# A change to a kernel

A Trainium2 kernel in raw Bass. Each change is traced through the code before it is run; then its result is given, and at the end why.

## The inputs

From the reference program:

~~~python
kernel_name = 'mk_early_fusion_d2_tok_img256_r4_02622d'
~~~

The reference program's inputs, by name, type and shape:

~~~text
x: float32 [8, 3, 64, 64]
txt: float32 [8, 77, 64]
L0_tok_ln1_g: float32 [192]
L0_tok_ln1_b: float32 [192]
L0_tok_W1: float32 [192, 64]
L0_tok_b1: float32 [64]
L0_tok_ln2_g: float32 [64]
L0_tok_ln2_b: float32 [64]
L0_tok_Wp1: float32 [64, 64]
L0_tok_bp1: float32 [64]
L0_tok_lnp_g: float32 [64]
L0_tok_lnp_b: float32 [64]
L0_tok_Wp2: float32 [64, 64]
L0_tok_bp2: float32 [64]
L0_attn_ln_g: float32 [64]
L0_attn_ln_b: float32 [64]
L0_attn_w_qkv: float32 [64, 768]
L0_attn_w_out: float32 [256, 64]
L0_attn_b_out: float32 [64]
L0_attn_res_kernel: float32 [8, 1, 33, 1]
L0_ffn_Wr: float32 [64, 8]
L0_ffn_br: float32 [8]
L0_ffn_ln_g: float32 [8, 64]
L0_ffn_ln_b: float32 [8, 64]
L0_ffn_W1: float32 [8, 64, 256]
L0_ffn_b1: float32 [8, 256]
L0_ffn_W2: float32 [8, 256, 64]
L0_ffn_b2: float32 [8, 64]
L1_attn_e: float32 [4, 512, 64]
L1_attn_p: float32 [512, 64]
L1_attn_ln_scale: float32 [64]
L1_attn_W_q: float32 [8, 64, 64]
L1_attn_W_k: float32 [8, 64, 64]
L1_attn_W_v: float32 [8, 64, 64]
L1_attn_W_o: float32 [64, 512]
L1_attn_gamma: float32 [1, 8, 1, 1]
L1_ffn_sW1: float32 [64, 64]
L1_ffn_sb1: float32 [64]
L1_ffn_sW2: float32 [64, 128]
L1_ffn_sb2: float32 [128]
L1_ffn_sW3: float32 [128, 64]
L1_ffn_sb3: float32 [64]
L1_ffn_eW1: float32 [4, 64, 128]
L1_ffn_eb1: float32 [4, 128]
L1_ffn_eW2: float32 [4, 128, 64]
L1_ffn_eb2: float32 [4, 64]
L1_ffn_eW3: float32 [4, 64, 64]
L1_ffn_eb3: float32 [4, 64]
L1_ffn_gW: float32 [64, 4]
L1_ffn_gb: float32 [4]
~~~

## The kernel

This version passes the check below. Parts that the changes do not touch are left out, as marked.

~~~python
from contextlib import ExitStack
import numpy as np
import concourse.bass as bass
from concourse import mybir
F32 = mybir.dt.float32
F32R = mybir.dt.float32r
ALU = mybir.AluOpType
ACT = mybir.ActivationFunctionType
AX = mybir.AxisListType
B = 8
D = 64
NI = 64
# ... lines 13 to 19 left out
NL = LM - ZL + 1
# ... lines 21 to 25 left out
DH = 32
# ... lines 27 to 33 left out
SW = NL + DH
ITERS = 6
# ... lines 36 to 85 left out
LOOP2 = ["f_x", "f_xw", "f_as", "f_pq", "f_pk", "f_v", "f_s3", "f_s1", "f_t3", "f_w", "f_t1", "f_q", "f_ka", "f_kd",
         "f_vu", "f_m3", "f_nm3", "f_mm1", "f_sub1", "f_e3", "f_e1", "f_p3", "f_z3", "f_r3", "f_w0", "f_z1", "f_e10",
         "f_p1", "f_pt", "f_m0", "f_y0", "f_m1", "f_m2", "f_sa", "f_n", "f_td", "f_st", "f_u", "f_o", "f_oo", "f_out",
# ... lines 89 to 92 left out
def program(nc, xpatch, txt, w1, ln1, vec, mat, wide, const, out):
    with ExitStack() as ctx:
# ... lines 95 to 102 left out
            done = [sems.pop(name) for name in list(sems) if name != "loaded"]
            nc.clear_and_free_semaphores(done)
            nc.all_engine_barrier()
        PS = ctx.enter_context(nc.psum_tensor("PS", [128, 8, 512], F32))
# ... lines 107 to 135 left out
        s_load = sem("loaded")
# ... lines 137 to 146 left out
        def atb(name, i, o, n, k):
            return i * (2 * n) + (o * n + k + 1 + FREE.get(name, 0))
# ... lines 149 to 156 left out
        def need(eng, *waits):
            for name, value in waits:
                eng.wait_ge(sem(name), value)
            eng.wait_ge(s_load, 16)
# ... lines 161 to 265 left out
        S = ExitStack()
# ... lines 267 to 469 left out
        S = ExitStack()
# ... lines 471 to 475 left out
        AS = ts("AS", [KP, 2, H, SW])
# ... lines 477 to 485 left out
        ST = ts("ST", [KP, H, SW])
        SA = ts("SA", [NL, H, SW])
        NN = ts("NN", [KP, H, SW])
        TD = ts("TD", [NL, H, SW])
# ... lines 490 to 606 left out
        HALVES = 2 * ITERS
        TAPS_AT = (0, 3, 2, 2, 1, 1, 1, 1, 0, 4, 0, 2)
        assert sum(TAPS_AT) == HALO + 1
        heads4 = lambda x: x.rearrange("p (g n) -> p g n", g=4)
        SMALL = slice(NL, SW)
        with nc.Block() as block:
            @block.sync
            def _(sp):
                started(sp, LOOP2)
                sp.sem_inc(sem("f_started"), 1)
            @block.tensor
            def _(pe):
                def front(i, o, k):
                    a = o % 2
                    if k == 0:
                        need(pe, ("f_x", atb("f_x", i, o, 1, 1)), ("f_pt", atb("f_pt", i, o, 3, 0)))
                        for j in range(4):
                            last = nc.tensor.matmul(PS[:, j // 2, (j % 2) * UL:(j % 2 + 1) * UL],
                                                    MA[0:KP, W_QKV + j * 128:W_QKV + (j + 1) * 128],
                                                    XS[:, :], start=True, stop=True)
                            if j % 2:
                                last.then_inc(sem("f_pk" if j == 3 else "f_pq"), 1)
                    elif k == 1:
                        need(pe, ("f_x", atb("f_x", i, o, 1, 1)))
                        for t in range(2):
                            last = nc.tensor.matmul(PS[0:UT, 2, t * 256:(t + 1) * 256], XS[:, t * UT:(t + 1) * UT],
                                                    MA[0:KP, W_QKV + 512:W_QKV + 768], start=True, stop=True)
                        last.then_inc(sem("f_v"), 1)
                    elif k in (2, 3):
                        for u in (2 * k - 4, 2 * k - 3):
                            if u == 0:
                                need(pe, ("f_q", atb("f_q", i, o, 1, 1)), ("f_ka", atb("f_ka", i, o, 1, 1)),
                                     ("f_kd", atb("f_kd", i, o, 1, 1)))
                            elif u == 2:
                                need(pe, ("f_vu", atb("f_vu", i, o, 1, 1)))
                            elif u == 3:
                                need(pe, ("f_e3", atb("f_e3", i, o, 4, 1)))
                            nc.tensor.matmul(PS[0:KP, u % 3, 0:2 * U].rearrange("p (g n) -> p g n", g=2),
                                             QM[:, u // 2, U:UL], KM[:, u // 2, u % 2 * 2:u % 2 * 2 + 2, 0:U],
                                             start=True, stop=True).then_inc(sem("f_s3"), 1)
                    elif k in (4, 5):
                        for u in (2 * k - 8, 2 * k - 7):
                            if u < 3:
                                need(pe, ("f_e3", atb("f_e3", i, o, 4, u + 2)))
                            else:
                                need(pe, ("f_sub1", atb("f_sub1", i, o, 4, 1)))
                            nc.tensor.matmul(PS[0:UT, (u + 1) % 3, 0:4 * KP].rearrange("p (g n) -> p g n", g=4),
                                             QM[:, u // 2, u % 2 * UT:(u % 2 + 1) * UT], KM[:, u // 2, :, U:UL],
                                             start=True, stop=True).then_inc(sem("f_s1"), 1)
                    elif k in (6, 7):
                        for u in (2 * k - 12, 2 * k - 11):
                            if u < 3:
                                need(pe, ("f_sub1", atb("f_sub1", i, o, 4, u + 2)))
                            else:
                                need(pe, ("f_p3", atb("f_p3", i, o, 4, 1)))
                            for g in range(2):
                                for t in range(2):
                                    c = (2 * g + t) * KP
                                    last = nc.tensor.transpose(PS[0:UT, (u + 2) % 3, c:c + KP],
                                                               E3[:, 2 * u + g, t * UT:(t + 1) * UT], ident[0:KP, 0:KP])
                            last.then_inc(sem("f_t3"), 1)
                    elif k == 8:
                        need(pe, ("f_p3", atb("f_p3", i, o, 4, 4)))
                        for h in range(H):
                            for t in range(2):
                                last = nc.tensor.matmul(PS[0:NL, 0, h * DH:(h + 1) * DH], P3[:, h, t, 0:NL],
                                                        VU[:, t, h * DH:(h + 1) * DH], start=t == 0, stop=t == 1)
                        last.then_inc(sem("f_w"), 1)
                    elif k in (10, 11):
                        for u in ((0, 1) if k == 10 else (2,)):
                            if u == 0:
                                need(pe, ("f_p1", atb("f_p1", i, o, 1, 1)))
                            elif u == 2:
                                need(pe, ("f_w0", atb("f_w0", i, o, 1, 1)))
                            for h in range(3 * u, min(3 * u + 3, H)):
                                for t in range(2):
                                    c = h % 3 * U + t * UT
                                    last = nc.tensor.transpose(PS[0:NL, (u + 1) % 3, c:c + KP], P1[:, 2 * h + t, :],
                                                               ident[0:KP, 0:KP])
                            last.then_inc(sem("f_t1"), 1)
                def taps(j0, j1):
                    for j in range(j0, j1):
                        c = j % 2 * D
                        nc.tensor.matmul(PS[c:c + D, 3, 0:NP], TAP[:, j, :], XW[:, 2 * j:2 * j + NP],
                                         start=j < 2, stop=j == HALO - 1, skip_group_check=True)
                def start(i, o):
# ... lines 693 to 698 stand in the diff
                        last.then_inc(sem("f_m0"), 1)
                def body(i, o, ahead):
                    j = 0
                    for it in range(ITERS):
                        for n in range(2):
                            for q in range(2):
                                c0 = NL if n and it == ITERS - 1 else 0
                                if n:
                                    need(pe, ("f_n", atb("f_n", i, o, HALVES, 2 * it + q + 1)))
                                elif it:
                                    need(pe, ("f_st", atb("f_st", i, o, HALVES, 2 * it - 1 + q)))
                                else:
# ... lines 711 to 717 stand in the diff
                            if ahead:
                                front(i, o + 1, k)
                            if TAPS_AT[k]:
                                if j == 0:
                                    need(pe, ("f_xw", atb("f_xw", i, o, 1, 1)), ("f_res", atb("f_res", i, o, 1, 0)))
                                taps(j, j + TAPS_AT[k])
                                j += TAPS_AT[k]
                    if ahead:
                        start(i, o + 1)
                    need(pe, ("f_u", atb("f_u", i, o, 1, 1)), ("f_pt", atb("f_pt", i, o, 3, 3)))
                    for h in range(H):
                        r, hh = h % 4, h // 4
                        last = nc.tensor.matmul(PS[32 * r:32 * r + 32, 6, hh * U:(hh + 1) * U], UU[:, h, :], PT[:, o, h, :],
                                                start=True, stop=True)
                    last.then_inc(sem("f_o"), 1)
                    need(pe, ("f_oo", atb("f_oo", i, o, 1, 1)))
                    for t in range(2):
                        wo = WI[:, X_WO + t * D:X_WO + (t + 1) * D]
                        nc.tensor.matmul(PS[0:D, 3, 0:COPIES * NI], wo,
                                         OO[:, t, 0:NI].unsqueeze(1).broadcast_to([128, COPIES, NI]),
                                         start=False, stop=False, skip_group_check=True)
                        last = nc.tensor.matmul(PS[0:D, 3, COPIES * NI:N], wo, OO[:, t, NI:NI + NX],
                                                start=False, stop=t == 1, skip_group_check=True)
                    last.then_inc(sem("f_out"), 1)
                pe.wait_ge(sem("f_started"), 1)
                for k in range(HALVES):
                    front(0, 0, k)
                start(0, 0)
                batches(pe, body)
            @block.scalar
            def _(act):
                def front(i, o, k):
                    a = o % 2
                    if k == 0:
                        need(act, ("f_pq", atb("f_pq", i, o, 1, 1)))
                        nc.scalar.copy(QM[:, :, :], PS[:, 0, 0:2 * UL].rearrange("p (j n) -> p j n", j=2)
                                       ).then_inc(sem("f_q"), 1)
                        need(act, ("f_pk", atb("f_pk", i, o, 1, 1)))
                        for r in (2, 3):
                            rows = slice(32 * r, 32 * r + 32)
                            last = nc.scalar.copy(KM[rows, :, r, :], PS[rows, 1, 0:2 * UL].rearrange("p (j n) -> p j n", j=2))
                        last.then_inc(sem("f_ka"), 1)
                    elif k in (2, 3):
                        for u in (2 * k - 4, 2 * k - 3):
                            need(act, ("f_nm3", atb("f_nm3", i, o, 4, u + 1)))
                            for g in range(2):
                                h = 2 * u + g
                                last = nc.scalar.activation(E3[0:NL, h, :], PS[0:NL, u % 3, g * U:(g + 1) * U], ACT.Exp,
                                                            scale=SC, bias=M3[:, h:h + 1], accum_out=Z3[:, 1, h:h + 1])
                            last.then_inc(sem("f_e3"), 1)
                    elif k in (6, 7):
                        if k == 6:
                            need(act, ("f_sub1", atb("f_sub1", i, o, 4, 4)))
                            nc.scalar.activation(E1_[:, :, :, :], E1_[:, :, :, :], ACT.Exp, scale=SC).then_inc(sem("f_e1"), 1)
                        for u in (2 * k - 12, 2 * k - 11):
                            need(act, ("f_t3", atb("f_t3", i, o, 4, u + 1)))
                            nc.scalar.copy(P3[0:UT, 2 * u:2 * u + 2, :, :].rearrange("p g t n -> p (g t n)"),
                                           PS[0:UT, (u + 2) % 3, 0:4 * KP]).then_inc(sem("f_p3"), 1)
                    elif k in (10, 11):
                        for u in ((0, 1) if k == 10 else (2,)):
                            need(act, ("f_t1", atb("f_t1", i, o, 3, u + 1)))
                            n = min(3, H - 3 * u)
                            nc.scalar.copy(PT[0:NL, a, 3 * u:3 * u + n, :].rearrange("p g n -> p (g n)"),
                                           PS[0:NL, (u + 1) % 3, 0:n * U]).then_inc(sem("f_pt"), 1)
                def body(i, o, ahead):
                    for q in range(2):
                        need(act, ("f_m0", atb("f_m0", i, o, 2, q + 1)))
                        both = heads4(PS[0:NL, 4 + q, 0:4 * SW])
                        nc.scalar.mul(ST[0:NL, 4 * q:4 * q + 4, 0:NL], both[:, :, 0:NL], RCK[:, 0:1])
                        nc.scalar.copy(ST[0:NL, 4 * q:4 * q + 4, SMALL], both[:, :, SMALL]).then_inc(sem("f_y0"), 1)
                    for it in range(ITERS):
                        c0 = NL if it == ITERS - 1 else 0
                        for q in range(2):
                            if it:
                                need(act, ("f_st", atb("f_st", i, o, HALVES, 2 * it - 1 + q)))
                            else:
                                need(act, ("f_y0", atb("f_y0", i, o, 2, q + 1)))
                            nc.scalar.mul(SA[:, 4 * q:4 * q + 4, c0:SW], ST[0:NL, 4 * q:4 * q + 4, c0:SW], S_D
                                          ).then_inc(sem("f_sa"), 1)
                        if ahead:
                            front(i, o + 1, 2 * it)
                            front(i, o + 1, 2 * it + 1)
                    need(act, ("f_st", atb("f_st", i, o, HALVES, HALVES)))
# ... lines 801 to 804 left out
                for k in range(HALVES):
# ... lines 806 to 808 left out
            def _(pool):
# ... lines 810 to 822 left out
                def body(i, o, ahead):
# ... lines 824 to 828 left out
                    for it in range(ITERS):
                        c0 = NL if it == ITERS - 1 else 0
                        for q in range(2):
                            need(pool, ("f_sa", atb("f_sa", i, o, HALVES, 2 * it + q + 1)),
                                 ("f_n", atb("f_n", i, o, HALVES, 2 * it + q + 1)))
                            nc.gpsimd.tensor_tensor(TD[:, 4 * q:4 * q + 4, c0:SW], SA[:, 4 * q:4 * q + 4, c0:SW],
                                                    NN[0:NL, 4 * q:4 * q + 4, c0:SW], ALU.subtract).then_inc(sem("f_td"), 1)
                        if ahead and it:
                            front(i, o + 1, 2 * it)
                pool.wait_ge(sem("f_started"), 1)
                for k in (0, 4, 8):
                    front(0, 0, k)
                batches(pool, body)
            @block.vector
            def _(dve):
                v = nc.vector
                def front(i, o, k):
                    a = o % 2
                    if k == 0:
                        need(dve, ("f_pk", atb("f_pk", i, o, 1, 1)))
                        for r in (0, 1):
                            rows = slice(32 * r, 32 * r + 32)
                            last = v.tensor_copy(KM[rows, :, r, :], PS[rows, 1, 0:2 * UL].rearrange("p (j n) -> p j n", j=2))
                        last.then_inc(sem("f_kd"), 1)
                    elif k == 1:
                        need(dve, ("f_v", atb("f_v", i, o, 1, 1)))
                        v.tensor_tensor(VU[0:UT, :, :], PS[0:UT, 2, :].rearrange("p (t n) -> p t n", t=2),
                                        CO[0:UT, C_KW:C_KW + 2].unsqueeze(2).broadcast_to([UT, 2, H * DH]),
                                        ALU.mult).then_inc(sem("f_vu"), 1)
                    elif k in (2, 3):
                        for u in (2 * k - 4, 2 * k - 3):
                            s3 = PS[0:NL, u % 3, 0:2 * U].rearrange("p (g n) -> p g n", g=2)
                            top = M3[:, 2 * u:2 * u + 2]
                            need(dve, ("f_s3", atb("f_s3", i, o, 4, u + 1)))
                            v.tensor_reduce(top, s3, AX.X, ALU.max).then_inc(sem("f_m3"), 1)
                            need(dve, ("f_m3", atb("f_m3", i, o, 4, u + 1)))
                            v.tensor_scalar(top, top, -SC, None, ALU.mult).then_inc(sem("f_nm3"), 1)
                    elif k in (4, 5):
                        for u in (2 * k - 8, 2 * k - 7):
                            s1 = PS[0:UT, (u + 1) % 3, 0:4 * KP].rearrange("p (g n) -> p g n", g=4)[:, :, 0:NL]
                            need(dve, ("f_s1", atb("f_s1", i, o, 4, u + 1)))
                            v.tensor_reduce(M1[:, u, :], s1, AX.X, ALU.max).then_inc(sem("f_mm1"), 1)
                            need(dve, ("f_mm1", atb("f_mm1", i, o, 4, u + 1)))
                            v.tensor_tensor(E1_[:, u // 2 * 4:u // 2 * 4 + 4, u % 2, :], s1,
                                            M1[:, u, :].unsqueeze(2).broadcast_to([UT, 4, NL]),
                                            ALU.subtract).then_inc(sem("f_sub1"), 1)
                    elif k == 6:
                        e1 = E1_[:, :, :, :].rearrange("p h t n -> p (h t) n")
                        need(dve, ("f_e1", atb("f_e1", i, o, 1, 1)))
                        v.tensor_reduce(Z1[:, 0, :], e1, AX.X, ALU.add).then_inc(sem("f_z1"), 1)
                        need(dve, ("f_z1", atb("f_z1", i, o, 3, 1)))
                        v.scalar_tensor_tensor(out=Z1[:, 1, :], in0=e1[:, :, 0], scalar=float(ZL - 1), in1=Z1[:, 0, :],
                                               op0=ALU.mult, op1=ALU.add).then_inc(sem("f_z1"), 1)
                    elif k == 7:
                        e1 = E1_[:, :, :, :].rearrange("p h t n -> p (h t) n")
                        need(dve, ("f_z1", atb("f_z1", i, o, 3, 2)))
                        v.reciprocal(Z1[:, 2, :], Z1[:, 1, :]).then_inc(sem("f_z1"), 1)
                        v.tensor_scalar(e1[:, :, 0], e1[:, :, 0], ROOT, None, ALU.mult).then_inc(sem("f_e10"), 1)
                        need(dve, ("f_e3", atb("f_e3", i, o, 4, 4)))
                        v.tensor_reduce(Z3[:, 0, :], E3[0:NL, :, 0:NI], AX.X, ALU.add).then_inc(sem("f_z3"), 1)
                    elif k == 8:
                        need(dve, ("f_z3", atb("f_z3", i, o, 4, 1)))
                        v.scalar_tensor_tensor(out=Z3[:, 2, :], in0=Z3[:, 0, :], scalar=float(COPIES - 1), in1=Z3[:, 1, :],
                                               op0=ALU.mult, op1=ALU.add).then_inc(sem("f_z3"), 1)
                        need(dve, ("f_z3", atb("f_z3", i, o, 4, 2)))
                        v.scalar_tensor_tensor(out=Z3[:, 3, :], in0=E3[0:NL, :, U - 1], scalar=float(PAD - 1), in1=Z3[:, 2, :],
                                               op0=ALU.mult, op1=ALU.add).then_inc(sem("f_z3"), 1)
                    elif k == 9:
                        need(dve, ("f_z3", atb("f_z3", i, o, 4, 3)))
                        v.reciprocal(Z3[:, 0, :], Z3[:, 3, :]).then_inc(sem("f_z3"), 1)
                        need(dve, ("f_z3", atb("f_z3", i, o, 4, 4)))
                        v.tensor_scalar(Z3[:, 2, :], Z3[:, 0, :], CO[0:NL, C_DV:C_DV + 1], None, ALU.mult
                                        ).then_inc(sem("f_r3"), 1)
                        need(dve, ("f_w", atb("f_w", i, o, 1, 1)), ("f_r3", atb("f_r3", i, o, 1, 1)))
                        v.tensor_tensor(AS[0:NL, a, :, SMALL], PS[0:NL, 0, 0:H * DH].rearrange("p (g n) -> p g n", g=H),
                                        Z3[:, 2, :].unsqueeze(2).broadcast_to([NL, H, DH]), ALU.mult).then_inc(sem("f_w0"), 1)
                def body(i, o, ahead):
                    for it in range(ITERS):
                        c0 = NL if it == ITERS - 1 else 0
                        for q in range(2):
                            need(dve, ("f_m1", atb("f_m1", i, o, HALVES, 2 * it + q + 1)))
                            v.scalar_tensor_tensor(out=NN[0:NL, 4 * q:4 * q + 4, :], in0=ST[0:NL, 4 * q:4 * q + 4, :],
                                                   scalar=N_S, in1=heads4(PS[0:NL, 4 + q, 0:4 * SW]),
                                                   op0=ALU.mult, op1=ALU.add).then_inc(sem("f_n"), 1)
                        if ahead:
                            front(i, o + 1, 2 * it)
                        for q in range(2):
                            need(dve, ("f_m2", atb("f_m2", i, o, HALVES, 2 * it + q + 1)),
# ... lines 917 to 923 stand in the diff
                            front(i, o + 1, 2 * it + 1)
                    b = bass.ds(i * 2 + o, 1)
                    flat = lambda x: x.rearrange("p a n -> p (a n)")
                    need(dve, ("f_out", atb("f_out", i, o, 1, 1)))
                    v.tensor_tensor(flat(HT[0:D, b, 0:COPIES * NI]).rearrange("p (r n) -> p r n", r=COPIES),
                                    PS[0:D, 3, 0:COPIES * NI].rearrange("p (r n) -> p r n", r=COPIES),
                                    flat(HX[:, b, 0:NI]).unsqueeze(1).broadcast_to([D, COPIES, NI]), ALU.add
                                    ).then_inc(sem("f_hx"), 1)
                    v.tensor_tensor(flat(HT[0:D, b, COPIES * NI:N]), PS[0:D, 3, COPIES * NI:N], flat(HX[:, b, NI:NI + NX]),
                                    ALU.add).then_inc(sem("f_hx"), 1)
                    need(dve, ("f_hx", atb("f_hx", i, o, 2, 2)))
                    v.tensor_tensor(flat(HT[0:D, b, 0:N]), PS[D:128, 3, 0:N], flat(HT[0:D, b, 0:N]), ALU.add
                                    ).then_inc(sem("f_res"), 1)
                dve.wait_ge(sem("f_started"), 1)
                for k in range(HALVES):
                    front(0, 0, k)
                batches(dve, body)
        phase_over()
        S.close()
        first.close()
        XM = sb("XM", [128, B + 1, NP], F32R)
        XR = sb("XR", [D, B, NP])
        XN = sb("XN", [D, B, NP])
        WR = sb("WR", [TT, B * NT, E0])
        WT = sb("WT", [128, B, NP], F32R)
        def chunk(t, c, p=D):
            return t[0:p, :, :].rearrange("p b n -> p (b n)")[:, CH * c:CH * (c + 1)]
        def router_pe(pe, tag, weights, n, ready):
            per = CH // TT
            assert CH % TT == 0
            for k in range(B * NT):
                if k % per == 0:
                    pe.wait_ge(ready, k // per + 1)
                last = nc.tensor.matmul(PS[0:TT, 7, k * n:(k + 1) * n], XR[:, k // NT, k % NT * TT:(k % NT + 1) * TT],
                                        weights, start=True, stop=True)
            last.then_inc(sem(tag + "_logit"), 1)
        def router_turn(pe, tag, n):
            pe.wait_ge(sem(tag + "_w"), 1)
            for k in range(B * NT):
                last = nc.tensor.transpose(PS[0:n, 1 + k // 5, k % 5 * TT:(k % 5 + 1) * TT], WR[:, k, 0:n],
                                           ident[0:TT, 0:TT])
            last.then_inc(sem(tag + "_turned"), 1)
        def router_act(act, tag, n, gates):
            act.wait_ge(sem(tag + "_sub"), 1)
            nc.scalar.activation(RE[:, :, 0:n], RD[:, :, 0:n], ACT.Exp).then_inc(sem(tag + "_exp"), 1)
            if gates:
                act.wait_ge(sem(tag + "_gsub"), 1)
                nc.scalar.activation(RE[:, :, 0:n], RD[:, :, 0:n], ACT.Exp).then_inc(sem(tag + "_gexp"), 1)
            act.wait_ge(sem(tag + "_turned"), 1)
            for q in range(5):
                w = min(5, B * NT - 5 * q) * TT
                nc.scalar.copy(WT[0:n, :, :].rearrange("p b n -> p (b n)")[:, 5 * TT * q:5 * TT * q + w],
                               PS[0:n, 1 + q, 0:w]).then_inc(sem(tag + "_wt"), 1)
        def router_dve(dve, tag, bias, n, gates):
            v = nc.vector
            K = B * NT
            steps = [0]
            def step(ins):
                ins.then_inc(sem(tag + "_step"), 1)
                steps[0] += 1
                dve.wait_ge(sem(tag + "_step"), steps[0])
            wide = lambda x: x.unsqueeze(2).broadcast_to([TT, K, n])
            iota = CO[0:TT, C_IOTA:C_IOTA + n].unsqueeze(1).broadcast_to([TT, K, n])
            L, D_, T, O1, O2 = (x[:, :, 0:n] for x in (RL, RD, RT, R1, R2))
            dve.wait_ge(sem(tag + "_logit"), 1)
            step(v.tensor_tensor(L, PS[0:TT, 7, 0:K * n].rearrange("p (k n) -> p k n", n=n),
                                 bias.unsqueeze(1).broadcast_to([TT, K, n]), ALU.add))
            step(v.tensor_reduce(RM[:, 0, :], L, AX.X, ALU.max))
            v.tensor_tensor(D_, L, wide(RM[:, 0, :]), ALU.subtract).then_inc(sem(tag + "_sub"), 1)
            top = RM[:, 0, :]
            for k, hot in enumerate((O1, O2)):
                step(v.tensor_tensor(T, L, wide(top), ALU.is_lt))
                step(v.scalar_tensor_tensor(out=T, in0=T, scalar=100.0, in1=iota, op0=ALU.mult, op1=ALU.add))
                step(v.tensor_reduce(RM[:, 1, :], T, AX.X, ALU.min))
                step(v.tensor_tensor(hot, iota, wide(RM[:, 1, :]), ALU.is_equal))
                if k == 0:
                    step(v.scalar_tensor_tensor(out=L, in0=hot, scalar=-1e30, in1=L, op0=ALU.mult, op1=ALU.add))
                    step(v.tensor_reduce(RM[:, 2, :], L, AX.X, ALU.max))
                    top = RM[:, 2, :]
            step(v.tensor_tensor(O1, O1, O2, ALU.add))
# ... lines 1004 to 1060 left out
        S = ExitStack()
# ... lines 1062 to 1133 left out
        S = ExitStack()
# ... lines 1135 to 1390 left out
        S = ExitStack()
# ... lines 1392 to 1586 left out
~~~

## The check

Each version is built for the chip and then run in the instruction-level simulator with its race detector on. The run must end, and the outputs must be finite and agree with the reference within bounds. A version can fail by a data race, a semaphore race, a deadlock, NaN or inf, wrong values, a read of memory that it has not written, or a refusal by the build. The simulator fills memory that was never written with NaN and refuses most reads of bytes that still belong to an earlier tile.

## Change 1, to the kernel above

~~~diff
--- before.py
+++ after.py
@@ -693,6 +693,7 @@
                     a = o % 2
                     need(pe, ("f_as", atb("f_as", i, o, 1, 1)), ("f_w0", atb("f_w0", i, o, 1, 1)))
                     for q in range(2):
+                        need(pe, ("f_st", atb("f_st", i, o, HALVES, q - 1)))
                         for h in range(4 * q, 4 * q + 4):
                             last = nc.tensor.matmul(PS[0:NL, 4 + q, (h % 4) * SW:(h % 4 + 1) * SW],
                                                     AS[:, a, h, 0:NL], AS[:, a, h, :], start=True, stop=True)
@@ -711,7 +712,7 @@
                                     need(pe, ("f_y0", atb("f_y0", i, o, 2, q + 1)))
                                 x = NN if n else ST
                                 for h in range(4 * q, 4 * q + 4):
-                                    last = nc.tensor.matmul(PS[0:NL, 4 + 2 * n + q, (h % 4) * SW + c0:(h % 4 + 1) * SW],
+                                    last = nc.tensor.matmul(PS[0:NL, 4 + q, (h % 4) * SW + c0:(h % 4 + 1) * SW],
                                                             x[:, h, 0:NL], x[:, h, c0:SW], start=True, stop=True)
                                 last.then_inc(sem("f_m2" if n else "f_m1"), 1)
                             k = 2 * it + n
@@ -917,7 +918,7 @@
                                  ("f_td", atb("f_td", i, o, HALVES, 2 * it + q + 1)))
                             v.scalar_tensor_tensor(
                                 out=ST[0:NL, 4 * q:4 * q + 4, c0:SW],
-                                in0=heads4(PS[0:NL, 6 + q, 0:4 * SW])[:, :, c0:SW],
+                                in0=heads4(PS[0:NL, 4 + q, 0:4 * SW])[:, :, c0:SW],
                                 scalar=S_M, in1=TD[:, 4 * q:4 * q + 4, c0:SW],
                                 op0=ALU.mult, op1=ALU.add).then_inc(sem("f_st"), 1)
                         if ahead:
~~~

### Trace

1. The diff, in order.
 - Hunk 1: `start` gains, per q, `need(pe, ("f_st", atb("f_st", i, o, HALVES, q - 1)))` before the AS products into bank 4+q.
 - Hunk 2: the n=1 product moves from bank `4 + 2 * n + q` (6, 7) to `4 + q` (4, 5). Columns and `f_m2` are unchanged.
 - Hunk 3: DVE's ST update reads bank `4 + q` instead of `6 + q`.

2. Wait values, hunk 1. HALVES is 12. With FREE at 0, `atb` gives 24i + 12o + k + 1.
 - The prologue `start(0, 0)` waits for 0 at q=0 and 1 at q=1. Could 1 never arrive? `started(sp, LOOP2)` covers "f_st". Its body is left out, but existing waits such as `atb("f_res", i, o, 1, 0)` use the same k=0 convention, and PE waits on `f_started` first. Any FREE offset shifts the new waits exactly as it shifts the old `f_st` waits.
 - For `start(i, o+1)` the base has moved by 12, so the values mean increments 11 and 12 of batch o.
 - DVE's two ST updates at it=5 are its 11th (q=0, bank 4) and 12th (q=1, bank 5). Each wait names the last reader of exactly its bank. At o=1 the base is 24(i+1), the next i.

3. Inside an iteration, n=0 then n=1 in one bank. At it=0, PE waits `f_y0` q+1, set by ACT's copy out of bank 4+q, then writes M1 and increments `f_m1`. DVE waits `f_m1` and reads 4+q into NN with `.then_inc(sem("f_n"), 1)`. Does n=1 overwrite M1 early? It waits `f_n` at 2*it+q+1: 1 for bank 4, 2 for bank 5. The increment sits on the reading instruction, so the read is over.

4. Next trip. At it=1, n=0 waits `f_st` at 2*it-1+q, 1 and 2, which are the it=0 updates of q=0 and q=1. Those are the reads hunk 3 moved into banks 4 and 5. At it=3 the values are 5 and 6, again those of it=2. The old wait protected the ST operand and now also covers the bank.

5. Last trip, it=5, c0=NL. M1 fills all columns; M2 writes only NL:SW of each head, leaving M1 values in 0:NL. Does DVE use the stale part? Its slice is `[:, :, c0:SW]`, so only M2 columns are taken. Each head has `start=True, stop=True`, and the Trainium skill's PSUM page says first_mm clears bits, not data, so neighbouring heads keep their values. M1 already used 4*SW columns from column 0, so the shape fits one bank.

6. Bank collision. The same page counts any two engines in one bank and quadrant as a collision, even at disjoint columns. PE on bank 4 may overlap DVE or ACT on bank 5, which is a different bank. Bank 4 itself passes PE → ACT → PE → DVE → PE → DVE → PE, and each arrow has its semaphore: `f_m0`, `f_y0`, `f_m1`, `f_n`, `f_m2`, `f_st`. No pair is left open.

7. Does the added wait create a cycle? PE enters `start(i, o+1)` after all M2 of batch o and `front` k=11. The last ST updates need `f_m2`, already issued, and `f_td`. Pool's TD needs `f_sa` and `f_n`. ACT issues both it=5 scalings before its fronts 10 and 11, whose `f_t1` PE has already produced. DVE at it=5 calls front 10 before ST, and that has no DVE branch; front 9 ran at it=4, on `f_w` issued earlier by PE. Nothing in that chain needs the new `f_m0`.

8. Bank 6 keeps the `f_o` output. It waits `f_u`, and PE then waits `f_oo` before continuing, so the next batch's `f_o` follows that. ACT's lines 801 to 804 are left out; no printed reader still expects M2 in banks 6 or 7.

9. Semaphore uniqueness. `f_st` rises only through DVE's in-order updates and the start credit. The new waiter adds no increment, and a wait for 0 is met trivially.

10. Weighing. The riskiest new access is the next batch's AS product into bank 4+q while DVE may still read M2. The added wait for the 11th and 12th `f_st` closes it. The alternation within a batch is closed by `f_n` and `f_st`. The cost should be some lost overlap at the batch boundary; the forecast is a pass, with a small remainder for the omitted lines.

Verdict before the run: it passes the check (chance of passing: 92 in 100).

### Result

The version passed the check. It also gave the right result on a Trainium2 chip.

## Why change 1 passed

A near version failed with a data race:

~~~text
PsumBankConflict: PSUM bank conflict (core 0): DVE READ(PS) and the earlier PE WRITE(PS) both use PSUM bank 4, partitions 0-31, and nothing orders them: the earlier instruction is PE instruction #422 and engine DVE is only synchronized with PE instructions through #409.
Prior Instruction I-1135 :  PE Matmult out=[dt.float32@PS_set+2294:[[4096, 91], [1, 123]]] in=[dt.float32@AS_set+1230:[[1968, 96], [1, 123]], dt.float32@AS_set+1230:[[1968, 96], [1, 91]]] start_tensor_calc=True stop_tensor_calc=True tile_size=(128, 128) tile_position=(0, 0) 
[cut]
~~~

From that version to this one:

~~~diff
--- before.py
+++ after.py
@@ -694,4 +694,5 @@
                     need(pe, ("f_as", atb("f_as", i, o, 1, 1)), ("f_w0", atb("f_w0", i, o, 1, 1)))
                     for q in range(2):
+                        need(pe, ("f_st", atb("f_st", i, o, HALVES, q - 1)))
                         for h in range(4 * q, 4 * q + 4):
                             last = nc.tensor.matmul(PS[0:NL, 4 + q, (h % 4) * SW:(h % 4 + 1) * SW],
~~~

The change leaves each product pair in banks 4 and 5. The exposed place is the next batch's AS product: `start` writes `PS[0:NL, 4 + q, ...]` while DVE may still be reading the last M2 from that bank through `in0=heads4(PS[0:NL, 4 + q, 0:4 * SW])[:, :, c0:SW]`. The older waits in `start`, on `f_as` and `f_w0`, do not cover that read. The added `need(pe, ("f_st", atb("f_st", i, o, HALVES, q - 1)))` does: for a following batch its two values stand for the 11th and 12th `f_st` of the batch before, the last reads of bank 4 and bank 5.

The near version lacks only this line. Its message names bank 4. The PE write has output offset 2294 = 2048 + 2*123 and AS offset 1230 = 984 + 2*123, so it is head 2 of `start` with a = 1. If #409 ends M2 for q=0, then four M2 matmuls, four transposes, two taps and heads 0 to 2 lead to #422. The DVE read is thus likely the last `f_st` update of q=0; the message is cut.

The rule is in the Trainium skill's PSUM page, and the message applies it: two engines in one bank and quadrant must be ordered. Within a batch, `f_y0`, `f_n` and the older `f_st` waits order the bank.

The trace in hindsight. The forecast was right. Step 2 decided it, by tying the new waits to the last reader of each bank, with step 6's chain of semaphores.

Step 4 is false in "the values are 5 and 6": those are the k arguments. By `atb`, with i = o = 0 and FREE at 0, the values waited for are 6 and 7, and at it=1 they are 2 and 3, not "1 and 2". Step 3's "1 for bank 4, 2 for bank 5" has the same slip: 2 and 3. The updates named are still the right ones, if the start adds one credit.

Step 2 leaned on the left-out body of `started`, and step 8 on the left-out ACT lines. The pass settles that the prologue wait is met and that no cycle arises in the run.

To carry over. When a product moves into a PSUM bank that another phase also writes, find the last reader of that bank and check that the next writer, here the next batch's `start`, is ordered after that reader, here by a wait on that reader's own increment.
